# A change to a kernel

A Trainium2 kernel in raw Bass. Each change is traced through the code before it is run; then its result is given, and at the end why.

## The inputs

From the reference program:

~~~python
kernel_name = 'mk_adj_preln_d4_adj_64_060e91'
~~~

The reference program's inputs, by name, type and shape:

~~~text
x: float32 [4096, 64]
adj: float32 [4096, 4096]
L0_gnn_W: float32 [64, 64]
L0_gnn_b: float32 [64]
L0_gnn_scale: float32 []
L0_gnn_Wq: float32 [64, 64]
L0_gnn_bq: float32 [64]
L0_gnn_scale_q: float32 []
L0_gnn_Wk: float32 [64, 64]
L0_gnn_bk: float32 [64]
L0_gnn_scale_k: float32 []
L0_gnn_att_bias: float32 []
L0_gnn_att_scale: float32 []
L1_gnn_weight: float32 [64, 64]
L1_gnn_bias: float32 [64]
L2_gnn_t: float32 [1]
L3_gnn_W: float32 [64, 128]
~~~

## The kernel

This version passes the check below. Parts that the changes do not touch are left out, as marked.

~~~python
from contextlib import ExitStack
import concourse.bass as bass
from concourse import mybir
F32 = mybir.dt.float32
F16 = mybir.dt.float16
BF16 = mybir.dt.bfloat16
F8 = mybir.dt.float8e4
I32 = mybir.dt.int32
I16 = mybir.dt.int16
ALU = mybir.AluOpType
ACT = mybir.ActivationFunctionType
AX = mybir.AxisListType
P = 128
LO = 2.0 ** 11
CUT = 100
BIAS = 127
EPS = 1e-5
TINY = 1e-8
FLT_MAX = 3.4028235e38
RSQRT_SEED = float(0x5F3759DF)
NC_ = P + 2 * 64 + 2
def gnn_program(nc, x_in, adj_in, w0_in, wqk_in, scalars_in, w1_in, w3h_in, w3n_in, consts_in, rank_in, out):
    N, D = x_in.shape
    T = N // P
    CH = 512
    CT = CH // P
    C = N // CH
    HALF = T // 2
    assert D == 64 and T == 32 and C == 8
    ctx = ExitStack()
    with ctx:
        def sb(name, shape, dt):
            return ctx.enter_context(nc.sbuf_tensor(name, shape, dt))
        def sem(name):
            return ctx.enter_context(nc.semaphore(name))
        adj8 = sb("adj8", [P, C, T, CH], F8)
        x = sb("x", [P, T, D], F32)
        feat = sb("feat", [P, T, D], F32)
        keys = sb("keys", [P, 2, N], F16)
        queries = sb("queries", [P, N], F16)
        att = sb("att", [P, 3, 2 * CH], F32)
        scratch = sb("scratch", [P, 5632], F32)
        consts = sb("consts", [P, NC_], F32)
        w0 = sb("w0", [D + 1, D], F32)
        wqk = sb("wqk", [D + 1, 2 * D], F32)
        c1 = sb("c1", [P, D], F32)
        c3 = sb("c3", [P, D], F32)
        w3h = sb("w3h", [D, D], F32)
        scal_row = sb("scal_row", [1, 5 + D], F32)
        ones_row = sb("ones_row", [1, P], F32)
        scal = sb("scal", [P, 5 + D], F32)
        exps = sb("exps", [P, 3], F32)
        zscale = sb("zscale", [P, 1], F32)
        zbias = sb("zbias", [P, 1], F32)
        warm = sb("warm", [P, 1], F32)
        ident16 = sb("ident16", [P, P], F16)
        rank_w = sb("rank_w", [P, P], BF16)
        carry_w = sb("carry_w", [P, P], BF16)
        st = sb("st", [P, 6, HALF], F32)
        stlq = sb("stlq", [P, 6 * 2 * 16], F32)
        stp = sb("stp", [P, 6, CT], F32)
        ident = consts[:, 0:P]
        c2 = consts[:, P:P + D]
        both = consts[:, P + D:P + 2 * D]
        hilo1, hilo3 = consts[:, NC_ - 2:NC_ - 1], consts[:, NC_ - 1:NC_]
        GT = HALF
        QT = 8
        turned = scratch[:, 0:4096].rearrange("p (r n) -> p r n", r=2)
        pair_rows = [scratch[:, at:at + 5 * D // 2 * QT].bitcast(F16).rearrange("p (t w) -> p t w", t=QT)
                     for at in (4096, 0)]
        rank_f32 = scratch[:, 4096:4352]
        stl = scratch[:, 5376:5568].rearrange("p (k t) -> p k t", k=6)
        stq = stlq[:, :].rearrange("p (k r t) -> p k r t", k=6, r=2)
        pairs_a = scratch[:, 0:2048].bitcast(F16).rearrange("p (t w) -> p t w", t=T)
        sums = scratch[:, 2048:4096].rearrange("p (r n) -> p r n", r=4)
        ysb = scratch[:, 4096:5120].rearrange("p (r t d) -> p r t d", r=4, t=CT)
        tmp_p = scratch[:, 5120:5632].rearrange("p (r t d) -> p r t d", r=2, t=CT)
        pairs_b = queries[:, :].rearrange("p (t w) -> p t w", t=T)
        rdeg = keys[:, :, :].rearrange("p a n -> p (a n)").bitcast(F32)
        att_bytes = att[:, :, :].rearrange("p r n -> p (r n)")
        NW = 8
        weights = att_bytes[:, 0:NW * CH // 2].bitcast(BF16).rearrange("p (r n) -> p r n", r=NW)
        weight_bits = att_bytes[:, 0:NW * CH // 2].bitcast(I16).rearrange("p (r n) -> p r n", r=NW)
        LATE = 2
        late = adj8[:, 0:LATE, :, :].rearrange("p c b n -> p (c b n)").bitcast(F32)\
            .rearrange("p (r n) -> p r n", n=QT * P)
        squares = late[:, 0:3, :]
        qk_rows = [late[:, 3 + r, :].rearrange("p (t w) -> p t w", t=QT) for r in range(2)]
        tmp_v = att_bytes[:, 2048:2560].rearrange("p (r t d) -> p r t d", r=2, t=CT)
        h_turned = att_bytes[:, 0:2 * CH].rearrange("p (r n) -> p r n", r=2)
        ps = ctx.enter_context(nc.psum_tensor("ps", [P, 8, CH], F32))
        ps_flat = ps[:, :, :].rearrange("p b n -> p (b n)")
        ps16 = ps_flat.bitcast(F16).rearrange("p (b n) -> p b n", b=8)
        x_loaded = [sem(f"x_loaded{g}") for g in range(2)]
        small_loaded = sem("small_loaded")
        scal_loaded = sem("scal_loaded")
        consts_loaded = sem("consts_loaded")
        warmed = sem("warmed")
        adj_loaded = [[sem(f"adj_loaded{c}_{h}") for h in range(2)] for c in range(C)]
        consts_cast = sem("consts_cast")
        ones_set = sem("ones_set")
        scal_spread = sem("scal_spread")
        scal_copied = sem("scal_copied")
        exps_ready = sem("exps_ready")
        z_params = sem("z_params")
        dve_step = sem("dve_step")
# ... lines 107 to 109 left out
        qk_summed = sem("qk_summed")
# ... lines 111 to 115 left out
        h_ready = sem("h_ready")
        h_turned_ps = sem("h_turned_ps")
        h_turned_sb = sem("h_turned_sb")
        lin_ready = sem("lin_ready")
        lin_acted = sem("lin_acted")
        feat_ready = sem("feat_ready")
        f_turned_ps = sem("f_turned_ps")
        f_turned_sb = sem("f_turned_sb")
        qk_ready = sem("qk_ready")
        qk_acted = sem("qk_acted")
# ... lines 126 to 149 left out
        def chunk_tiles(c):
            return slice(c * CT, (c + 1) * CT)
        L0_CHUNKS = list(range(C))[::-1]
        STEPS = T // 2
        WIDE = STEPS + 2
# ... lines 155 to 158 left out
        Z_BANK = [(0, 4)[n % 2] if n < WIDE else (0, 4, 2)[(n - WIDE) % 3] for n in range(len(L0))]
        SUM_BANK = [2] + [6 + i % 2 for i in range(1, C)]
        ROUND = C // 2
        L1 = [(r, b, r * ROUND + q) for r in range(2) for b in range(T)[::-1] for q in range(ROUND)]
        LAG = 2
        SUM_LAG = 6
        Y_LAG = SUM_LAG + 2
        def ends_chunk(n):
            return L1[n][2] if 0 <= n < len(L1) and L1[n][1] == 0 else None
        OPEN = 6
        AHEAD = 8
        QK_POOL = [1, 3]
        BY_DVE = {0: [], 1: [4, 5, 6], 2: [0, 1, 3, 4, 6, 7]}
        BY_POOL = {0: L0_CHUNKS, 1: [0, 1, 2, 3, 7], 2: [2, 5]}
        def wait_updated(eng, layer, chunks):
            for by, done in ((BY_DVE[layer], node_dve[layer]), (BY_POOL[layer], node_pool[layer])):
                last = max([by.index(c) + 1 for c in chunks if c in by], default=0)
                if last:
                    eng.wait_ge(done, last)
        def chain(eng, counter):
            n = [0]
            def do(ins):
                n[0] += 1
                ins.then_inc(counter, 1)
                eng.wait_ge(counter, n[0])
            return do
        def rsqrt(eng, do, y, v, t, vh):
            do(eng.tensor_scalar(y.bitcast(I32), v.bitcast(I32), -0.5, RSQRT_SEED, ALU.mult, ALU.add))
            do(eng.tensor_scalar(vh, v, -0.5, 1.0, ALU.mult, ALU.mult))
            for _ in range(3):
                do(eng.tensor_tensor(t, y, y, ALU.mult))
                do(eng.tensor_tensor(t, t, vh, ALU.mult))
                if eng is gpsimd:
                    do(eng.tensor_scalar(t, t, 1.0, 1.5, ALU.mult, ALU.add))
                    do(eng.tensor_tensor(y, y, t, ALU.mult))
                else:
                    do(eng.scalar_tensor_tensor(y, t, 1.5, y, ALU.add, ALU.mult))
        def lorentz_factor(eng, do, S, scale_times, done):
            scale_times(eng, do, S)
            do(eng.tensor_tensor(S[2], S[0], S[0], ALU.mult))
            do(eng.tensor_scalar(S[2], S[2], 1.0, -1.0, ALU.mult, ALU.add))
            do(eng.tensor_scalar(S[1], S[1], FLT_MAX, TINY, ALU.min, ALU.max))
            do(eng.tensor_tensor(S[1], S[1], S[2], ALU.mult))
            rsqrt(eng, do, S[3], S[1], S[4], S[5])
            eng.tensor_tensor(S[3], S[3], S[2], ALU.mult).then_inc(done, 1)
        def feature_times(eng, do, S):
            do(eng.tensor_scalar(S[0], S[0], exps[:, 0:1], 1.1, ALU.mult, ALU.add))
        def qk_times(eng, do, S):
            times = S[0].rearrange("p (t s) -> p t s", s=2)
            do(eng.tensor_tensor(times, times, exps[:, 1:3].unsqueeze(1).to_broadcast([P, QT, 2]), ALU.mult))
            do(eng.tensor_scalar(S[0], S[0], 1.0, 1.1, ALU.mult, ALU.add))
        def qk_stats(u):
            return [stq[:, k, u % 2, :] for k in range(6)]
        def row_sum(eng, do, total, v, work):
            if eng is not gpsimd:
                do(eng.tensor_reduce(total, v, AX.X, ALU.add))
                return
            width = D // 2
            do(eng.tensor_tensor(work[:, :, 0:width], v[:, :, 0:width], v[:, :, width:D], ALU.add))
            while width > 2:
                width //= 2
                do(eng.tensor_tensor(work[:, :, 0:width], work[:, :, 0:width], work[:, :, width:2 * width], ALU.add))
            do(eng.tensor_tensor(total, work[:, :, 0], work[:, :, 1], ALU.add))
        def spread(v, n):
            return v.unsqueeze(2).to_broadcast([P, v.shape[1], n])
        def node_update(eng, do, layer, c, y, s, tmp, pairs, done):
            on_dve = eng is not gpsimd
            tiles = chunk_tiles(c)
            X, H = x[:, tiles, :], feat[:, tiles, :]
# ... lines 228 to 271 left out
            if layer == 0:
                do(eng.tensor_tensor(X, X, scal[:, 5:5 + D].unsqueeze(1).to_broadcast([P, CT, D]), ALU.add))
            eng.tensor_scalar(lo, a, LO, 1.0, ALU.mult, ALU.mult).then_inc(done, 1)
            eng.wait_ge(done, (BY_DVE if on_dve else BY_POOL)[layer].index(c) + 1)
        gpsimd = nc.gpsimd
        block = ctx.enter_context(nc.Block())
        @block.sync
        def _(sp):
            xr = x_in.rearrange("(t p) d -> p t d", p=P)
            for g in (1, 0):
                sp.dma_start(x[:, g * GT:(g + 1) * GT, :], xr[:, g * GT:(g + 1) * GT, :]).then_inc(x_loaded[g], 16)
            for dst, src in ((w0, w0_in), (wqk, wqk_in), (rank_f32, rank_in), (c1, w1_in),
                             (w3h, w3h_in), (c3, w3n_in)):
                sp.dma_start(dst[:, :], src).then_inc(small_loaded, 16)
            outr = out.rearrange("(t p) d -> p t d", p=P)
            for c in range(C):
                sp.wait_ge(out_ready, c + 1)
                sp.dma_start(outr[:, chunk_tiles(c), :], x[:, chunk_tiles(c), :]).then_inc(out_stored, 16)
            sp.wait_ge(out_stored, 16 * C)
        @block.gpsimd
        def _(pool):
            def load(chunks):
                for c in chunks:
                    for h in (1, 0):
                        dst = adj8[:, c, h * HALF:(h + 1) * HALF, :].rearrange("p b n -> p (b n)")
                        src = adj_in[:, c, h * HALF * CH:(h + 1) * HALF * CH]
                        pool.dma_start(dst, src, max_dma_last_dim=2048).then_inc(adj_loaded[c][h], 16)
            load(L0_CHUNKS[:-LATE])
            assert pool is gpsimd
            do = chain(pool, pool_step)
            pool.wait_ge(exps_ready, 1)
            for u in QK_POOL:
                pool.wait_ge(qk_summed, u + 1)
                lorentz_factor(pool, do, qk_stats(u), qk_times, qk_factor_pool)
            pool.wait_ge(pairs_stored, 3 * T // QT)
            load(L0_CHUNKS[-LATE:])
            for layer, pairs in ((0, pairs_a), (1, pairs_b), (2, pairs_a)):
                for c in BY_POOL[layer]:
                    n = L0_CHUNKS.index(c) if layer == 0 else c
                    pool.wait_ge(y_copied[layer], n + 1)
                    node_update(pool, do, layer, c, ysb[:, n % 4], stp, tmp_p, pairs, node_pool[layer])
        @block.scalar
        def _(act):
            act.dma_start(scal_row[:, :], scalars_in).then_inc(scal_loaded, 16)
            act.dma_start(consts[:, :], consts_in).then_inc(consts_loaded, 16)
            act.wait_ge(scal_spread, 1)
            act.activation(scal[:, :], ps[:, 7, 0:5 + D], ACT.Copy).then_inc(scal_copied, 1)
            act.wait_ge(scal_copied, 1)
            act.activation(exps[:, :], scal[:, 0:3], ACT.Exp).then_inc(exps_ready, 1)
            act.wait_ge(exps_ready, 1)
            act.activation(warm[:, :], scal[:, 0:1], ACT.Sigmoid).then_inc(warmed, 1)
            for g in range(2):
                act.wait_ge(ln_centred, g + 1)
                for q in range(2):
                    tiles = slice((1 - g) * GT + q * QT, (1 - g) * GT + (q + 1) * QT)
                    act.activation(squares[:, g, q * QT * D:(q + 1) * QT * D].rearrange("p (t d) -> p t d", d=D),
                                   feat[:, tiles, :], ACT.Square).then_inc(ln_squares, 1)
            def turned_to_sb(u, ps_sem, sb_sem):
                act.wait_ge(ps_sem, u + 1)
                act.activation(turned[0:D, u // 2, (u % 2) * QT * P:(u % 2 + 1) * QT * P],
                               ps_flat[0:D, (u % 2) * QT * P:(u % 2 + 1) * QT * P], ACT.Copy).then_inc(sb_sem, 1)
            def lorentz_inputs(view, sq, times, ready, n, acted):
                act.wait_ge(ready, n + 1)
                act.activation(times, view[..., 0], ACT.Sigmoid).then_inc(acted, 1)
                act.activation(sq, view, ACT.Square).then_inc(acted, 1)
            def feat_inputs(g):
                lin = ps_flat[:, (4 + 2 * g) * CH:(6 + 2 * g) * CH].rearrange("p (t d) -> p t d", d=D)
                lorentz_inputs(lin, squares[:, (2 + g) % 3, :].rearrange("p (t d) -> p t d", d=D),
                               stl[:, 0, g * GT:(g + 1) * GT], lin_ready, 2 * g + 1, lin_acted)
            def qk_inputs(u):
                if u >= 2:
                    act.wait_ge(qk_rows_ready, u - 1)
                lin = ps_flat[:, (4 + 2 * (u % 2)) * CH:(6 + 2 * (u % 2)) * CH]
                lorentz_inputs(lin.rearrange("p (t s d) -> p t s d", s=2, d=D),
                               squares[:, (u + 1) % 2, :].rearrange("p (t s d) -> p t s d", s=2, d=D),
                               stq[:, 0, u % 2, :].rearrange("p (t s) -> p t s", s=2),
                               qk_ready, u, qk_acted)
            def high_halves(u):
                act.wait_ge(qk_rows_ready, u + 1)
                if u >= 2:
                    act.wait_ge(pairs_turned, 3 * (u - 1))
                rows = pair_rows[u % 2]
                act.activation(rows[:, :, D:2 * D], qk_rows[u % 2][:, :, D:2 * D], ACT.Copy).then_inc(high_ready, 1)
                act.activation(rows[:, :, 3 * D:4 * D], qk_rows[u % 2][:, :, 0:D], ACT.Copy).then_inc(high_ready, 1)
            def store_pairs(u, pieces=(0, 1, 2)):
                tiles = (1 - u // 2) * GT + u % 2 * QT
                cols = slice(tiles * P, (tiles + QT) * P)
                for m in pieces:
                    dst = (keys[:, 0, cols], keys[:, 1, cols], queries[:, cols])[m]
                    act.wait_ge(pairs_turned, 3 * u + m + 1)
                    act.activation(dst, ps16[:, m if u < 2 else 3, :], ACT.Copy).then_inc(pairs_stored, 1)
            for u in range(2):
                turned_to_sb(u, h_turned_ps, h_turned_sb)
# ... lines 365 to 380 left out
            for n in range(len(L0) + 5):
# ... lines 382 to 395 left out
                if n >= STEPS and n % STEPS == 2 or n == len(L0) + 2:
                    i = (n - 3) // STEPS
                    act.wait_ge(att_used, (i + 1) * STEPS)
                    act.activation(sums[:, i % 4, :], ps[:, SUM_BANK[i], :], ACT.Copy).then_inc(sum_copied[0], 1)
                if n >= STEPS and n % STEPS == 4 or n == len(L0) + 4:
                    i = (n - 5) // STEPS
# ... lines 402 to 404 left out
                    act.activation(ysb[:, i % 4], ps[:, 6 + i % 2, 0:CT * D].rearrange("p (t d) -> p t d", d=D),
                                   ACT.Copy).then_inc(y_copied[0], 1)
            for s in range(len(L1) + Y_LAG + 1):
                if s < len(L1) and s % 2 == 0:
# ... lines 409 to 414 left out
                if c is not None:
                    act.wait_ge(weight_used, s - SUM_LAG + 1)
                    act.activation(sums[:, c % 4, :], ps[:, 4 + c % ROUND, :], ACT.Copy).then_inc(sum_copied[1], 1)
                c = ends_chunk(s - Y_LAG)
                if c is not None:
# ... lines 420 to 424 left out
                    act.activation(ysb[:, c % 4], ps[:, 4 + c % ROUND, 0:CT * D].rearrange("p (t d) -> p t d", d=D),
                                   ACT.Copy).then_inc(y_copied[1], 1)
            for c in range(C):
                act.wait_ge(sum_ready[2], c + 1)
                act.activation(sums[:, c % 4, :], ps[:, c % OPEN, :], ACT.Copy).then_inc(sum_copied[2], 1)
                act.wait_ge(y_ready[2], c + 1)
                if c < 4:
# ... lines 432 to 434 left out
                act.activation(ysb[:, c % 4], ps[:, 6 + c % 2, 0:CT * D].rearrange("p (t d) -> p t d", d=D),
                               ACT.Copy).then_inc(y_copied[2], 1)
            for c in range(C):
                act.wait_ge(h3_turned_ps, c + 1)
                if c >= 2:
                    act.wait_ge(y_ready[3], c - 1)
                act.activation(h_turned[0:D, c % 2, :], ps[0:D, 6, :], ACT.Copy).then_inc(h3_turned_sb, 1)
        @block.tensor
        def _(pe):
            pe.wait_ge(scal_loaded, 16)
            pe.wait_ge(ones_set, 1)
            pe.matmul(ps[:, 7, 0:5 + D], ones_row[:, :], scal_row[:, :], start=True, stop=True).then_inc(scal_spread, 1)
            pe.wait_ge(scal_copied, 1)
            def turn(u, ready, ps_sem, free_sem, n):
                pe.wait_ge(ready, u // 2 + 1)
                if n:
                    pe.wait_ge(free_sem, n)
                for t in range(QT):
                    at = u % 2 * QT + t
                    last = pe.transpose(ps_flat[0:D, at * P:(at + 1) * P], feat[:, (1 - u // 2) * GT + at, :], ident)
                last.then_inc(ps_sem, 1)
            def linear(u):
                pe.wait_ge(h_turned_sb, u + 1)
                for t in range(QT):
                    at = u % 2 * QT + t
                    last = pe.matmul(ps[:, 4 + u, t * D:(t + 1) * D], turned[0:D + 1, u // 2, at * P:(at + 1) * P],
                                     w0[:, :], start=t == 0, stop=True, skip_group_check=True)
                last.then_inc(lin_ready, 1)
            def linear_qk(u):
                pe.wait_ge(f_turned_sb, u + 1)
                if u < 2:
                    pe.wait_ge(feat_ready, u + 1)
                else:
                    pe.wait_ge(qk_rows_ready, u - 1)
                for t in range(QT):
                    b = 4 + 2 * (u % 2) + t // 4
                    last = pe.matmul(ps[:, b, (t % 4) * P:(t % 4 + 1) * P],
                                     turned[0:D + 1, u // 2, (u % 2 * QT + t) * P:(u % 2 * QT + t + 1) * P],
                                     wqk[:, :], start=t % 4 == 0, stop=True, skip_group_check=True)
                last.then_inc(qk_ready, 1)
            def turn_pairs(u, pieces=(0, 1, 2)):
                pe.wait_ge(qk_pairs, u + 1)
                if u == 0:
                    pe.wait_ge(f_turned_sb, 4)
                for m in pieces:
                    if u:
                        pe.wait_ge(pairs_stored, 3 * u + m if u >= 2 else m + 1)
                    at = (D, 0, 3 * D)[m]
                    for t in range(QT):
                        last = pe.transpose(ps16[:, m if u < 2 else 3, t * P:(t + 1) * P],
                                            pair_rows[u % 2][:, t, at:at + P], ident16[:, :])
                    last.then_inc(pairs_turned, 1)
            pe.wait_ge(consts_loaded, 16)
            turn(0, h_ready, h_turned_ps, None, 0)
            turn(1, h_ready, h_turned_ps, None, 0)
            pe.wait_ge(small_loaded, 16 * 6)
            pe.wait_ge(ones_set, 3)
            linear(0)
            linear(1)
            turn(2, h_ready, h_turned_ps, h_turned_sb, 1)
            turn(3, h_ready, h_turned_ps, h_turned_sb, 2)
            linear(2)
            linear(3)
            turn(0, feat_ready, f_turned_ps, h_turned_sb, 3)
            turn(1, feat_ready, f_turned_ps, h_turned_sb, 4)
            linear_qk(0)
            turn(2, feat_ready, f_turned_ps, f_turned_sb, 1)
            turn(3, feat_ready, f_turned_ps, f_turned_sb, 2)
            linear_qk(1)
            linear_qk(2)
            turn_pairs(0)
            linear_qk(3)
            turn_pairs(1)
            def combine(layer, c, slot, bank):
                pe.wait_ge(sum_copied[layer], c + 1)
                for t in range(CT):
                    y = ps[:, bank, t * D:(t + 1) * D]
                    w = {0: both, 1: c1[:, :], 2: c2, 3: c3[:, :]}[layer]
                    last = pe.matmul(y, sums[:, slot, t * P:(t + 1) * P], w, start=t == 0, stop=layer != 3,
                                     skip_group_check=True)
                    if layer == 3:
                        last = pe.matmul(y, h_turned[0:D, c % 2, t * P:(t + 1) * P], w3h[:, :], start=False,
                                         stop=True, skip_group_check=True)
                last.then_inc(y_ready[layer], 1)
            for n in range(len(L0) + LAG + 4):
                if n < len(L0):
                    c, k = L0[n]
                    if n == 0:
                        pe.wait_ge(pairs_stored, 3 * 2)
                    elif n == 1:
                        pe.wait_ge(qk_rows_ready, 3)
                    elif Z_BANK[n] not in Z_BANK[:n]:
                        pe.wait_ge(sum_copied[0], 1)
                    else:
                        pe.wait_ge(att_ready, max(m for m in range(n) if Z_BANK[m] == Z_BANK[n]) + 1)
                    if n == STEPS // 2:
                        pe.wait_ge(pairs_stored, 3 * 4)
                    for h in range(2):
# ... lines 533 to 536 left out
                        last = pe.matmul(z, keys[:, 1, j], q, start=False, stop=True)
                    last.then_inc(z_ready, 1)
                if n in P_T2:
                    turn_pairs(2, [P_T2.index(n)])
                if n in P_T3:
                    turn_pairs(3, [P_T3.index(n)])
                if LAG <= n < len(L0) + LAG:
# ... lines 544 to 549 left out
                    for h in range(2):
                        last = pe.matmul(ps[h * D:(h + 1) * D, SUM_BANK[i], :], feat[:, 2 * k + h, :],
                                         att[:, m % 3, h * CH:(h + 1) * CH], start=first,
                                         stop=m % STEPS == STEPS - 1)
                    last.then_inc(att_used, 1)
                if n >= STEPS + LAG + 3 and (n - LAG - 3) % STEPS == 0 or n == len(L0) + LAG + 3:
                    combine(0, (n - LAG - 3) // STEPS - 1, ((n - LAG - 3) // STEPS - 1) % 4,
                            6 + ((n - LAG - 3) // STEPS - 1) % 2)
            def aggregate(layer, pairs, c, blocks, first, final):
                for b in blocks:
                    last = pe.matmul(ps[:, c % OPEN, :], pairs[:, b, :], adj8[:, c, b, :],
                                     start=first and b == blocks[0], stop=final and b == blocks[-1])
                if final:
                    last.then_inc(sum_ready[layer], 1)
            def chunk_blocks(a, b):
                return list(range(a * CT, b * CT))
            pe.wait_ge(consts_cast, 5)
            for s in range(len(L1) + Y_LAG):
                if s < len(L1):
# ... lines 569 to 573 left out
                    pe.matmul(ps[:, c % ROUND, :], rank_w[:, :], adj8[:, c, b, :], start=b == T - 1, stop=True,
                              skip_group_check=True).then_inc(rank_ready, 1)
                if LAG <= s < len(L1) + LAG:
                    n = s - LAG
# ... lines 578 to 581 left out
                    if b == 0:
                        last.then_inc(count_ready, 1)
                if s == len(L1) + SUM_LAG:
                    pe.wait_ge(deg_read, ROUND + 1)
                    wait_updated(pe, 1, range(0, AHEAD // CT))
                    aggregate(2, pairs_b, 0, range(AHEAD), True, False)
                if ends_chunk(s - Y_LAG) is not None:
                    c = ends_chunk(s - Y_LAG)
                    combine(1, c, c % 4, 4 + c % ROUND)
                if SUM_LAG <= s < len(L1) + SUM_LAG:
                    n = s - SUM_LAG
                    r, b, c = L1[n]
                    if r == 0 and b % CT == CT - 1:
                        wait_updated(pe, 0, [b // CT])
                    if r == 0 and b == T - 1:
                        pe.wait_ge(y_copied[0], C)
# ... lines 598 to 601 left out
            for layer, pairs in ((2, pairs_b), (3, pairs_a)):
# ... lines 603 to 619 left out
                for c in range(C + 1):
# ... lines 621 to 625 left out
                    if layer == 3 and c < C:
# ... lines 627 to 630 left out
                        for t in range(CT):
                            last = pe.transpose(ps[0:D, 6, t * P:(t + 1) * P], feat[:, c * CT + t, :], ident)
                        last.then_inc(h3_turned_ps, 1)
                    if c >= 1:
                        m = c - 1
# ... lines 636 to 642 left out
                                pe.wait_ge(out_ready, m)
                        combine(layer, m, m % 4, 7 if layer == 3 else 6 + m % 2)
        @block.vector
        def _(dve):
            do = chain(dve, dve_step)
            dve.memset(ones_row[:, :], 1.0).then_inc(ones_set, 1)
            for r in range(2):
                dve.memset(turned[D:D + 1, r, :], 1.0).then_inc(ones_set, 1)
            def rows_of(g):
                tiles = slice((1 - g) * GT, (2 - g) * GT)
                return x[:, tiles, :], feat[:, tiles, :]
            def x_sum(g):
                dve.wait_ge(x_loaded[1 - g], 16)
                do(dve.tensor_reduce(stl[:, g, 0:GT], rows_of(g)[0], AX.X, ALU.add))
            def centre(g):
                X, H = rows_of(g)
                dve.scalar_tensor_tensor(H, spread(stl[:, g, 0:GT], D), -1.0 / D, X, ALU.mult, ALU.add)\
                   .then_inc(ln_centred, 1)
            def variance(g):
                dve.wait_ge(ln_squares, 2 * g + 2)
                sq = squares[:, g, :].rearrange("p (t d) -> p t d", d=D)
                do(dve.tensor_reduce(st[:, 2, :], sq, AX.X, ALU.add))
                do(dve.tensor_scalar(st[:, 2, :], st[:, 2, :], 1.0 / D, EPS, ALU.mult, ALU.add))
            def normalise(g):
                rsqrt(dve, do, st[:, 3, :], st[:, 2, :], st[:, 4, :], st[:, 5, :])
                H = rows_of(g)[1]
                dve.wait_ge(ln_centred, g + 1)
                dve.scalar_tensor_tensor(H, H, 0.0, spread(st[:, 3, :], D), ALU.max, ALU.mult)\
                   .then_inc(h_ready, 1)
            x_sum(0)
            centre(0)
# ... lines 674 to 676 left out
            normalise(0)
            dve.wait_ge(h_ready, 1)
            variance(1)
            normalise(1)
            dve.wait_ge(exps_ready, 1)
            do(dve.reciprocal(zscale[:, :], scal[:, 4:5]))
            do(dve.tensor_scalar(zscale[:, :], zscale[:, :], 2.0, None, ALU.mult))
            dve.tensor_tensor(zbias[:, :], zscale[:, :], scal[:, 3:4], ALU.add).then_inc(z_params, 1)
            dve.wait_ge(small_loaded, 16 * 6)
            dve.wait_ge(consts_loaded, 16)
            dve.tensor_copy(ident16[:, :], ident).then_inc(consts_cast, 1)
            dve.tensor_copy(rank_w[:, :], rank_f32[:, 0:P]).then_inc(consts_cast, 1)
            dve.tensor_copy(carry_w[:, :], rank_f32[:, P:2 * P]).then_inc(consts_cast, 1)
            dve.tensor_scalar(c1[:, :], c1[:, :], hilo1, None, ALU.mult).then_inc(consts_cast, 1)
            dve.tensor_scalar(c3[:, :], c3[:, :], hilo3, None, ALU.mult).then_inc(consts_cast, 1)
            def feature_stats(g):
                return [stl[:, k, g * GT:(g + 1) * GT] for k in range(6)]
            def sum_squares(g):
                sq = squares[:, (2 + g) % 3, :].rearrange("p (t d) -> p t d", d=D)
                dve.wait_ge(lin_acted, 2 * g + 2)
                do(dve.tensor_reduce(feature_stats(g)[1], sq[:, :, 1:D], AX.X, ALU.add))
                lorentz_factor(dve, do, feature_stats(g), feature_times, lin_factor)
                dve.wait_ge(lin_factor, g + 1)
            def features(g):
                lin = ps_flat[:, (4 + 2 * g) * CH:(6 + 2 * g) * CH].rearrange("p (t d) -> p t d", d=D)
                F = feat[:, (1 - g) * GT:(2 - g) * GT, :]
                dve.wait_ge(h_turned_ps, 2 * g + 2)
                do(dve.tensor_tensor(F, lin, spread(stl[:, 3, g * GT:(g + 1) * GT], D), ALU.mult))
                dve.tensor_copy(F[:, :, 0], stl[:, 0, g * GT:(g + 1) * GT]).then_inc(feat_ready, 1)
            def qk_sum_squares(u):
                sq = squares[:, (u + 1) % 2, :].rearrange("p (t s d) -> p t s d", s=2, d=D)
                dve.wait_ge(qk_acted, 2 * u + 2)
                dve.tensor_reduce(stq[:, 1, u % 2, :].rearrange("p (t s) -> p t s", s=2), sq[:, :, :, 1:D],
                                  AX.X, ALU.add).then_inc(qk_summed, 1)
            def queries_keys(u):
                lin = ps_flat[:, (4 + 2 * (u % 2)) * CH:(6 + 2 * (u % 2)) * CH]\
# ... lines 713 to 717 left out
                else:
                    lorentz_factor(dve, do, qk_stats(u), qk_times, qk_factor_dve)
                    dve.wait_ge(qk_factor_dve, u // 2 + 1)
                do(dve.tensor_tensor(rows, lin, factors.unsqueeze(3).to_broadcast([P, QT, 2, D]), ALU.mult))
                do(dve.tensor_scalar(rows[:, :, 0, 0], times[:, :, 0], -1.0, None, ALU.mult))
                dve.tensor_copy(rows[:, :, 1, 0], times[:, :, 1]).then_inc(qk_rows_ready, 1)
            def low_halves(u):
                klo, khi, klo2, qhi, qlo = (pair_rows[u % 2][:, :, m * D:(m + 1) * D] for m in range(5))
                dve.wait_ge(high_ready, 2 * u + 2)
                do(dve.tensor_tensor(klo, qk_rows[u % 2][:, :, D:2 * D], khi, ALU.subtract))
                do(dve.tensor_tensor(qlo, qk_rows[u % 2][:, :, 0:D], qhi, ALU.subtract))
                dve.tensor_copy(klo2, klo).then_inc(qk_pairs, 1)
            for g in range(2):
                sum_squares(g)
                features(g)
            qk_sum_squares(0)
# ... lines 734 to 757 left out
            for s in range(len(L1) + LAG):
# ... lines 759 to 765 left out
                if c is not None:
                    dve.wait_ge(count_ready, c + 1)
                    dve.tensor_scalar(rdeg[:, c * CH:(c + 1) * CH], ps[:, c % ROUND, :], -1.0 / P, 1.0, ALU.mult,
                                      ALU.max).then_inc(deg_read, 1)
                if s < len(L1) and s % 2 == 1 and L1[s][0] == 1:
                    w = ROUND * CH // (len(L1) // 4)
                    at = (s - len(L1) // 2) // 2 * w
                    dve.wait_ge(deg_read, ROUND)
                    dve.reciprocal(rdeg[:, at:at + w], rdeg[:, at:at + w]).then_inc(deg_ready, 1)
            for layer, pairs in ((1, pairs_b), (2, pairs_a)):
                for c in BY_DVE[layer]:
                    dve.wait_ge(y_copied[layer], c + 1)
                    node_update(dve, do, layer, c, ysb[:, c % 4], st[:, :, 0:CT], tmp_v, pairs, node_dve[layer])
                if layer == 1:
                    dve.wait_ge(deg_read, C)
                    dve.reciprocal(rdeg[:, ROUND * CH:C * CH], rdeg[:, ROUND * CH:C * CH]).then_inc(deg_ready, 1)
            for c in range(C + 1):
                if c < C:
# ... lines 784 to 791 left out
                if c >= 1:
                    m = c - 1
                    dve.wait_ge(y_ready[3], m + 1)
                    X = x[:, chunk_tiles(m), :]
                    dve.scalar_tensor_tensor(X, ps[:, 7, 0:CT * D].rearrange("p (t d) -> p t d", d=D), 0.0, X,
                                             ALU.max, ALU.add).then_inc(out_ready, 1)
def kernel(**inputs):
    import numpy as np
# ... lines 800 to 802 left out
    N, D = a["x"].shape
    T, C = N // 128, 8
    consts = np.zeros((128, NC_), np.float32)
    consts[:, 0:128] = np.eye(128)
    consts[:, 128:192] = np.concatenate([np.eye(D), np.eye(D) * 2.0 ** -11])
    j = np.arange(128)
    rank = 128.0 * (100.0 * np.eye(128) - (j[:, None] > j[None, :]))
    consts[:, 192:256] = np.concatenate([np.eye(D)] * 2)
    consts[:, 256] = np.where(j < D, 2.0 ** 27, 2.0 ** 16)
    consts[:, 257] = np.where(j < D, 1.0, 2.0 ** -11)
    W3 = a["L3_gnn_W"]
    arrays = {
        "x_in": np.ascontiguousarray(a["x"]),
        "adj_in": np.ascontiguousarray(
            a["adj"].T.reshape(T, 128, C, N // C).transpose(1, 2, 0, 3)).reshape(128, C, T * (N // C)),
        "w0_in": np.concatenate([a["L0_gnn_W"].T, a["L0_gnn_b"][None]]),
        "wqk_in": np.concatenate([
            np.concatenate([a["L0_gnn_Wq"].T, a["L0_gnn_bq"][None]]),
            np.concatenate([a["L0_gnn_Wk"].T, a["L0_gnn_bk"][None]])], axis=1),
        "scalars_in": np.concatenate([np.stack([a[k] for k in (
            "L0_gnn_scale", "L0_gnn_scale_q", "L0_gnn_scale_k", "L0_gnn_att_bias", "L0_gnn_att_scale")]),
            a["L1_gnn_bias"]])[None],
        "w1_in": np.concatenate([a["L1_gnn_weight"]] * 2),
        "w3h_in": np.ascontiguousarray(W3[:, :D].T),
        "w3n_in": np.concatenate([W3[:, D:].T] * 2),
        "consts_in": consts,
        "rank_in": np.concatenate([rank, -128.0 - rank], axis=1).astype(np.float32),
    }
    nc = bacc.Bacc("TRN2", target_bir_lowering=False, num_devices=1)
    args = [nc.dram_tensor(k, v.shape, mybir.dt.from_np(v.dtype), kind="ExternalInput").ap()
            for k, v in arrays.items()]
    out = nc.dram_tensor("out", (N, D), F32, kind="ExternalOutput").ap()
# ... lines 835 to 838 left out
~~~

## The check

Each version is built for the chip and then run in the instruction-level simulator with its race detector on. The run must end, and the outputs must be finite and agree with the reference within bounds. A version can fail by a data race, a semaphore race, a deadlock, NaN or inf, wrong values, a read of memory that it has not written, or a refusal by the build. The simulator fills memory that was never written with NaN and refuses most reads of bytes that still belong to an earlier tile.

## Change 1, to the kernel above

~~~diff
--- before.py
+++ after.py
@@ -19,7 +19,7 @@
 FLT_MAX = 3.4028235e38
 RSQRT_SEED = float(0x5F3759DF)
 NC_ = P + 2 * 64 + 2
-def gnn_program(nc, x_in, adj_in, w0_in, wqk_in, scalars_in, w1_in, w3h_in, w3n_in, consts_in, rank_in, out):
+def gnn_program(nc, x_in, adj_in, w0_in, wqk_in, biases_in, scalars_in, w1_in, w3h_in, w3n_in, consts_in, rank_in, out):
     N, D = x_in.shape
     T = N // P
     CH = 512
@@ -41,8 +41,6 @@
         att = sb("att", [P, 3, 2 * CH], F32)
         scratch = sb("scratch", [P, 5632], F32)
         consts = sb("consts", [P, NC_], F32)
-        w0 = sb("w0", [D + 1, D], F32)
-        wqk = sb("wqk", [D + 1, 2 * D], F32)
         c1 = sb("c1", [P, D], F32)
         c3 = sb("c3", [P, D], F32)
         w3h = sb("w3h", [D, D], F32)
@@ -65,9 +63,9 @@
         hilo1, hilo3 = consts[:, NC_ - 2:NC_ - 1], consts[:, NC_ - 1:NC_]
         GT = HALF
         QT = 8
-        turned = scratch[:, 0:4096].rearrange("p (r n) -> p r n", r=2)
         pair_rows = [scratch[:, at:at + 5 * D // 2 * QT].bitcast(F16).rearrange("p (t w) -> p t w", t=QT)
                      for at in (4096, 0)]
+        biases = scratch[0:1, 2048:2048 + 2 * CH].rearrange("p (b n) -> p b n", b=2)
         rank_f32 = scratch[:, 4096:4352]
         stl = scratch[:, 5376:5568].rearrange("p (k t) -> p k t", k=6)
         stq = stlq[:, :].rearrange("p (k r t) -> p k r t", k=6, r=2)
@@ -85,6 +83,9 @@
         late = adj8[:, 0:LATE, :, :].rearrange("p c b n -> p (c b n)").bitcast(F32)\
             .rearrange("p (r n) -> p r n", n=QT * P)
         squares = late[:, 0:3, :]
+        turned = late[:, 5:7, :].rearrange("p r (h n) -> p (r h) n", h=2)
+        w0 = late[:, 7, 0:2 * D]
+        wqk = late[:, 7, 2 * D:6 * D]
         qk_rows = [late[:, 3 + r, :].rearrange("p (t w) -> p t w", t=QT) for r in range(2)]
         tmp_v = att_bytes[:, 2048:2560].rearrange("p (r t d) -> p r t d", r=2, t=CT)
         h_turned = att_bytes[:, 0:2 * CH].rearrange("p (r n) -> p r n", r=2)
@@ -95,6 +96,7 @@
         small_loaded = sem("small_loaded")
         scal_loaded = sem("scal_loaded")
         consts_loaded = sem("consts_loaded")
+        biases_loaded = sem("biases_loaded")
         warmed = sem("warmed")
         adj_loaded = [[sem(f"adj_loaded{c}_{h}") for h in range(2)] for c in range(C)]
         consts_cast = sem("consts_cast")
@@ -177,13 +179,14 @@
                     eng.wait_ge(done, last)
         def chain(eng, counter):
             n = [0]
-            def do(ins):
+            def do(ins, later=False):
                 n[0] += 1
                 ins.then_inc(counter, 1)
-                eng.wait_ge(counter, n[0])
+                if not later:
+                    eng.wait_ge(counter, n[0])
             return do
         def rsqrt(eng, do, y, v, t, vh):
-            do(eng.tensor_scalar(y.bitcast(I32), v.bitcast(I32), -0.5, RSQRT_SEED, ALU.mult, ALU.add))
+            do(eng.tensor_scalar(y.bitcast(I32), v.bitcast(I32), -0.5, RSQRT_SEED, ALU.mult, ALU.add), later=True)
             do(eng.tensor_scalar(vh, v, -0.5, 1.0, ALU.mult, ALU.mult))
             for _ in range(3):
                 do(eng.tensor_tensor(t, y, y, ALU.mult))
@@ -194,10 +197,10 @@
                 else:
                     do(eng.scalar_tensor_tensor(y, t, 1.5, y, ALU.add, ALU.mult))
         def lorentz_factor(eng, do, S, scale_times, done):
+            do(eng.tensor_scalar(S[1], S[1], FLT_MAX, TINY, ALU.min, ALU.max), later=True)
             scale_times(eng, do, S)
             do(eng.tensor_tensor(S[2], S[0], S[0], ALU.mult))
             do(eng.tensor_scalar(S[2], S[2], 1.0, -1.0, ALU.mult, ALU.add))
-            do(eng.tensor_scalar(S[1], S[1], FLT_MAX, TINY, ALU.min, ALU.max))
             do(eng.tensor_tensor(S[1], S[1], S[2], ALU.mult))
             rsqrt(eng, do, S[3], S[1], S[4], S[5])
             eng.tensor_tensor(S[3], S[3], S[2], ALU.mult).then_inc(done, 1)
@@ -280,9 +283,9 @@
             xr = x_in.rearrange("(t p) d -> p t d", p=P)
             for g in (1, 0):
                 sp.dma_start(x[:, g * GT:(g + 1) * GT, :], xr[:, g * GT:(g + 1) * GT, :]).then_inc(x_loaded[g], 16)
-            for dst, src in ((w0, w0_in), (wqk, wqk_in), (rank_f32, rank_in), (c1, w1_in),
-                             (w3h, w3h_in), (c3, w3n_in)):
-                sp.dma_start(dst[:, :], src).then_inc(small_loaded, 16)
+            for dst, src in ((w0, w0_in), (wqk, wqk_in), (rank_f32, rank_in), (c1[:, :], w1_in),
+                             (w3h[:, :], w3h_in), (c3[:, :], w3n_in)):
+                sp.dma_start(dst, src).then_inc(small_loaded, 16)
             outr = out.rearrange("(t p) d -> p t d", p=P)
             for c in range(C):
                 sp.wait_ge(out_ready, c + 1)
@@ -313,6 +316,7 @@
         @block.scalar
         def _(act):
             act.dma_start(scal_row[:, :], scalars_in).then_inc(scal_loaded, 16)
+            act.dma_start(biases[:, :, :], biases_in).then_inc(biases_loaded, 16)
             act.dma_start(consts[:, :], consts_in).then_inc(consts_loaded, 16)
             act.wait_ge(scal_spread, 1)
             act.activation(scal[:, :], ps[:, 7, 0:5 + D], ACT.Copy).then_inc(scal_copied, 1)
@@ -328,8 +332,7 @@
                                    feat[:, tiles, :], ACT.Square).then_inc(ln_squares, 1)
             def turned_to_sb(u, ps_sem, sb_sem):
                 act.wait_ge(ps_sem, u + 1)
-                act.activation(turned[0:D, u // 2, (u % 2) * QT * P:(u % 2 + 1) * QT * P],
-                               ps_flat[0:D, (u % 2) * QT * P:(u % 2 + 1) * QT * P], ACT.Copy).then_inc(sb_sem, 1)
+                act.activation(turned[:, u, :], ps[:, u, :], ACT.Copy).then_inc(sb_sem, 1)
             def lorentz_inputs(view, sq, times, ready, n, acted):
                 act.wait_ge(ready, n + 1)
                 act.activation(times, view[..., 0], ACT.Sigmoid).then_inc(acted, 1)
@@ -449,28 +452,33 @@
                 pe.wait_ge(ready, u // 2 + 1)
                 if n:
                     pe.wait_ge(free_sem, n)
-                for t in range(QT):
-                    at = u % 2 * QT + t
-                    last = pe.transpose(ps_flat[0:D, at * P:(at + 1) * P], feat[:, (1 - u // 2) * GT + at, :], ident)
+                tile = (1 - u // 2) * GT + u % 2 * QT
+                for t in range(0, QT, 2):
+                    last = pe.transpose(ps[:, u, t * D:(t + 2) * D],
+                                        feat[:, tile + t:tile + t + 2, :].rearrange("p t d -> p (t d)"), ident)
                 last.then_inc(ps_sem, 1)
+            def bias(bank, which):
+                return pe.matmul(ps[:, bank, :], ones_row[:, :], biases[:, which, :], start=True, stop=False,
+                                 skip_group_check=True)
             def linear(u):
                 pe.wait_ge(h_turned_sb, u + 1)
-                for t in range(QT):
-                    at = u % 2 * QT + t
-                    last = pe.matmul(ps[:, 4 + u, t * D:(t + 1) * D], turned[0:D + 1, u // 2, at * P:(at + 1) * P],
-                                     w0[:, :], start=t == 0, stop=True, skip_group_check=True)
+                for t in range(0, QT, 2):
+                    last = pe.matmul(ps[:, 4 + u, t * D:(t + 2) * D], turned[:, u, t * D:(t + 2) * D],
+                                     w0, start=False, stop=True, skip_group_check=True)
                 last.then_inc(lin_ready, 1)
-            def linear_qk(u):
-                pe.wait_ge(f_turned_sb, u + 1)
+            def bias_qk(u):
                 if u < 2:
                     pe.wait_ge(feat_ready, u + 1)
                 else:
                     pe.wait_ge(qk_rows_ready, u - 1)
-                for t in range(QT):
-                    b = 4 + 2 * (u % 2) + t // 4
-                    last = pe.matmul(ps[:, b, (t % 4) * P:(t % 4 + 1) * P],
-                                     turned[0:D + 1, u // 2, (u % 2 * QT + t) * P:(u % 2 * QT + t + 1) * P],
-                                     wqk[:, :], start=t % 4 == 0, stop=True, skip_group_check=True)
+                for h in range(2):
+                    bias(4 + 2 * (u % 2) + h, 1)
+            def linear_qk(u):
+                pe.wait_ge(f_turned_sb, u + 1)
+                for t in range(0, QT, 2):
+                    last = pe.matmul(ps[:, 4 + 2 * (u % 2) + t // 4, t % 4 * P:(t % 4 + 2) * P],
+                                     turned[:, u, t * D:(t + 2) * D], wqk, start=False, stop=True,
+                                     skip_group_check=True)
                 last.then_inc(qk_ready, 1)
             def turn_pairs(u, pieces=(0, 1, 2)):
                 pe.wait_ge(qk_pairs, u + 1)
@@ -484,37 +492,40 @@
                         last = pe.transpose(ps16[:, m if u < 2 else 3, t * P:(t + 1) * P],
                                             pair_rows[u % 2][:, t, at:at + P], ident16[:, :])
                     last.then_inc(pairs_turned, 1)
+            pe.wait_ge(biases_loaded, 16)
+            for u in range(4):
+                bias(4 + u, 0)
             pe.wait_ge(consts_loaded, 16)
-            turn(0, h_ready, h_turned_ps, None, 0)
-            turn(1, h_ready, h_turned_ps, None, 0)
+            for u in (0, 1):
+                turn(u, h_ready, h_turned_ps, None, 0)
             pe.wait_ge(small_loaded, 16 * 6)
-            pe.wait_ge(ones_set, 3)
             linear(0)
             linear(1)
-            turn(2, h_ready, h_turned_ps, h_turned_sb, 1)
-            turn(3, h_ready, h_turned_ps, h_turned_sb, 2)
+            for u in (2, 3):
+                turn(u, h_ready, h_turned_ps, None, 0)
             linear(2)
             linear(3)
-            turn(0, feat_ready, f_turned_ps, h_turned_sb, 3)
-            turn(1, feat_ready, f_turned_ps, h_turned_sb, 4)
-            linear_qk(0)
-            turn(2, feat_ready, f_turned_ps, f_turned_sb, 1)
-            turn(3, feat_ready, f_turned_ps, f_turned_sb, 2)
-            linear_qk(1)
+            for g in range(2):
+                for u in (2 * g, 2 * g + 1):
+                    turn(u, feat_ready, f_turned_ps, h_turned_sb, u + 1)
+                bias_qk(g)
+                linear_qk(g)
+            bias_qk(2)
             linear_qk(2)
             turn_pairs(0)
+            bias_qk(3)
             linear_qk(3)
             turn_pairs(1)
             def combine(layer, c, slot, bank):
+                if layer == 3:
+                    for t in range(CT):
+                        pe.matmul(ps[:, bank, t * D:(t + 1) * D], h_turned[0:D, c % 2, t * P:(t + 1) * P], w3h[:, :],
+                                  start=t == 0, stop=False, skip_group_check=True)
+                w = {0: both, 1: c1[:, :], 2: c2, 3: c3[:, :]}[layer]
                 pe.wait_ge(sum_copied[layer], c + 1)
                 for t in range(CT):
-                    y = ps[:, bank, t * D:(t + 1) * D]
-                    w = {0: both, 1: c1[:, :], 2: c2, 3: c3[:, :]}[layer]
-                    last = pe.matmul(y, sums[:, slot, t * P:(t + 1) * P], w, start=t == 0, stop=layer != 3,
-                                     skip_group_check=True)
-                    if layer == 3:
-                        last = pe.matmul(y, h_turned[0:D, c % 2, t * P:(t + 1) * P], w3h[:, :], start=False,
-                                         stop=True, skip_group_check=True)
+                    last = pe.matmul(ps[:, bank, t * D:(t + 1) * D], sums[:, slot, t * P:(t + 1) * P], w,
+                                     start=layer != 3 and t == 0, stop=True, skip_group_check=True)
                 last.then_inc(y_ready[layer], 1)
             for n in range(len(L0) + LAG + 4):
                 if n < len(L0):
@@ -646,8 +657,6 @@
         def _(dve):
             do = chain(dve, dve_step)
             dve.memset(ones_row[:, :], 1.0).then_inc(ones_set, 1)
-            for r in range(2):
-                dve.memset(turned[D:D + 1, r, :], 1.0).then_inc(ones_set, 1)
             def rows_of(g):
                 tiles = slice((1 - g) * GT, (2 - g) * GT)
                 return x[:, tiles, :], feat[:, tiles, :]
@@ -724,7 +733,7 @@
             def low_halves(u):
                 klo, khi, klo2, qhi, qlo = (pair_rows[u % 2][:, :, m * D:(m + 1) * D] for m in range(5))
                 dve.wait_ge(high_ready, 2 * u + 2)
-                do(dve.tensor_tensor(klo, qk_rows[u % 2][:, :, D:2 * D], khi, ALU.subtract))
+                do(dve.tensor_tensor(klo, qk_rows[u % 2][:, :, D:2 * D], khi, ALU.subtract), later=True)
                 do(dve.tensor_tensor(qlo, qk_rows[u % 2][:, :, 0:D], qhi, ALU.subtract))
                 dve.tensor_copy(klo2, klo).then_inc(qk_pairs, 1)
             for g in range(2):
@@ -810,15 +819,20 @@
     consts[:, 192:256] = np.concatenate([np.eye(D)] * 2)
     consts[:, 256] = np.where(j < D, 2.0 ** 27, 2.0 ** 16)
     consts[:, 257] = np.where(j < D, 1.0, 2.0 ** -11)
+    def twice(w):
+        both = np.zeros((2 * w.shape[0], 2 * w.shape[1]), w.dtype)
+        both[:w.shape[0], :w.shape[1]] = w
+        both[w.shape[0]:, w.shape[1]:] = w
+        return both
     W3 = a["L3_gnn_W"]
     arrays = {
         "x_in": np.ascontiguousarray(a["x"]),
         "adj_in": np.ascontiguousarray(
             a["adj"].T.reshape(T, 128, C, N // C).transpose(1, 2, 0, 3)).reshape(128, C, T * (N // C)),
-        "w0_in": np.concatenate([a["L0_gnn_W"].T, a["L0_gnn_b"][None]]),
-        "wqk_in": np.concatenate([
-            np.concatenate([a["L0_gnn_Wq"].T, a["L0_gnn_bq"][None]]),
-            np.concatenate([a["L0_gnn_Wk"].T, a["L0_gnn_bk"][None]])], axis=1),
+        "w0_in": twice(a["L0_gnn_W"].T),
+        "wqk_in": twice(np.concatenate([a["L0_gnn_Wq"].T, a["L0_gnn_Wk"].T], axis=1)),
+        "biases_in": np.stack([np.tile(a["L0_gnn_b"], 8),
+                               np.tile(np.concatenate([a["L0_gnn_bq"], a["L0_gnn_bk"]]), 4)])[None],
         "scalars_in": np.concatenate([np.stack([a[k] for k in (
             "L0_gnn_scale", "L0_gnn_scale_q", "L0_gnn_scale_k", "L0_gnn_att_bias", "L0_gnn_att_scale")]),
             a["L1_gnn_bias"]])[None],
~~~

### Trace

1. The diff, in order.
   - The signature gains `biases_in`.
   - The SBUF tensors `w0` and `wqk` are removed. `turned` leaves `scratch[:, 0:4096]`. `biases` becomes `scratch[0:1, 2048:3072]`.
   - `turned` becomes `late` rows 5 and 6 as four slots of 512. `w0` and `wqk` are columns 0:128 and 128:384 of `late` row 7.
   - A semaphore `biases_loaded` is added.
   - `do` gains `later=True`, which skips the wait. It is used in `rsqrt`, `lorentz_factor` (whose clamp of `S[1]` moves to the front) and `low_halves`.
   - The SP loads take APs, and ACT gets the bias DMA.
   - `turned_to_sb` copies bank u, and `turn` transposes two tiles at once.
   - `bias` and `bias_qk` are new. `linear` and `linear_qk` use doubled weights with `start=False`.
   - The PE prologue is reordered and the `ones_set` 3 wait goes. `combine` issues the layer 3 h part first.
   - The two memsets of row D go.
   - The host builds `twice(...)` and `biases_in`.

2. Memory in `late`. Chunks 0 and 1 hold 2*32*512 = 32768 bytes, which is 8192 F32, or eight rows of 1024. Squares use rows 0-2, `qk_rows` rows 3-4, `turned` rows 5-6 and the weights row 7. Nothing overlaps. The adjacency DMA for chunks 1 and 0 comes after `pool.wait_ge(pairs_stored, 3 * T // QT)`, that is 12. The twelfth store needs `turn_pairs(3)`, which needs the rows made from `linear_qk(3)`, so every read of `turned`, `w0` and `wqk` is over.

3. `biases` in scratch. `pair_rows` occupies 4096:5376 and 0:1280, `rank_f32` 4096:4352 and `stl` 5376:5568, none touching 2048:3072. `sums` does cover it, but its first write waits for `att_used` 16, which the PE raises after its last bias matmul. The host array is (1, 2, 512), since 64*8 and 128*4 are both 512. The dict order matches the signature. `pe.wait_ge(biases_loaded, 16)` precedes the first read.

4. Transpose and weights. For u=0, tile = 16, and t = 0, 2, 4, 6 fills bank 0 in four blocks of 128 columns. For u=3, tile = 8, bank 3. Each block has rows (tile parity, d), so the full 128 partitions are written and the copy `turned[:, u, :]` from `ps[:, u, :]` reads no unwritten bytes. The block-diagonal w0 is 128x128, giving tile t in the first 64 columns and t+1 in the next. For wqk, 128x256, t=6 lands in the second bank at 256:512, the last two tiles of eight. This matches the old layout.

5. Does the bias survive until the linear matmul? `bias(4 + u, 0)` writes banks 4-7 with `start=True`, after `pe.wait_ge(scal_copied, 1)` freed bank 7. The turns write banks 0-3 only. The Trainium skill's PSUM page says a matmul without `first_mm` adds where the bit is set, and the bias set all 512 columns. `linear(u)` therefore adds. For q/k, `bias_qk(0)` and `bias_qk(1)` wait for `feat_ready` 1 and 2, after `features` read the banks. `bias_qk(2)` and `bias_qk(3)` wait for `qk_rows_ready` 1 and 2. All four are ordered.

6. Reuse of banks 0-3 and of the `turned` slots. The feature turn u waits for `h_turned_sb` u+1, so bank u has been copied. ACT overwrites slot u after `f_turned_ps`, which follows `feat_ready`, which follows `lin_ready` 2 or 4, so `linear(u)` has read it. `turn_pairs(0)` waits for `f_turned_sb` 4. PE still meets its waits in an order its old program allowed, so no new cycle appears.

7. Removed memsets. `ones_set` now reaches 1, and the printed PE wait for 3 is gone. `ones_row` is covered by the wait for 1 ahead of every bias.

8. `later=True` in `rsqrt`. The first instruction reads v and writes y. The next reads v and writes vh, and waits for the full count n, which needs both increments. `t = y*y` comes after, closed on both DVE and Pool. In `low_halves`, klo and qlo are disjoint, and the count before `dve.tensor_copy(klo2, klo)` covers klo.

9. The moved clamp. Who wrote `S[1]`, and is that write waited for? In `sum_squares` the reduction is `do(dve.tensor_reduce(...))`, so it is waited for. On Pool, `pool.wait_ge(qk_summed, u + 1)` precedes the call. For u = 0 and 2 on DVE, the reduction in `qk_sum_squares` ends with `.then_inc(qk_summed, 1)` and no wait. `queries_keys` then calls `lorentz_factor(dve, do, qk_stats(u), ...)`.

10. Before the change that call opened with `qk_times` (two `do` instructions on `S[0]`, which ACT wrote), then two on `S[2]`, and only then the clamp. Each waited on `dve_step` from an instruction queued behind the reduction. Now the first DVE instruction of the call is `do(eng.tensor_scalar(S[1], S[1], FLT_MAX, TINY, ALU.min, ALU.max), later=True)`. It reads and rewrites `stq[:, 1, u % 2, :]`. The Trainium skill's VectorE page states that the DRAIN does not make a same-engine read-after-write safe without a semaphore.

11. Does anything else intervene for u=0? `qk_sum_squares(0)` follows `features(1)`. If `qk_sum_squares(1)` lies between, its wait is on `qk_acted` from ACT, which says nothing about DVE's first reduction. `low_halves(0)` needs `queries_keys(0)` first. Part of `queries_keys` and the lines after `qk_sum_squares(0)` are left out. No printed DVE line waits on `qk_summed`, and the diff adds none.

12. `combine` for layer 3. The first h matmul clears the bank's bits and writes at t=0, and t=1..3 overwrite where bits are clear. The sums matmuls then add with `start=False`. The bank 7 guard `pe.wait_ge(out_ready, m)` stands before the call. The sum is the same.

13. Operand checks. The bias matmul is K=1 against 512 fp32 columns, one bank. The fp32 transpose is 128x128 with `ident`. SBUF use falls.

14. Weighing. Layout, bias accumulation, aliasing and the counted waits close. What stays open is the clamp of `S[1]` for u=0, which by the printed lines reads the DVE reduction's output with no semaphore between them. The detector would be expected to report this read-after-write on `stq` before any output is compared. The doubt is an unseen wait on `qk_summed`. The forecast is a data race.

Verdict before the run: it fails with a data race (chance of passing: 36 in 100).

### Result

The version failed with a data race.

~~~text
RaceCondition: Single-core race (core 0)
READ(stlq) without proper synchronization with prior op WRITE(stlq) which is DVE instruction #82, but this READ is only synchronized with DVE instructions through #80.
Prior Instruction I-5884 : DVE TensorReduce wait:S[qk_acted]>=2 out=[dt.float32@stlq_set+32:[[192, 128], [1, 16]]] in=[dt.float32@adj8_set+1025:[[32768, 128], [64, 16], [1, 63]]] op=AluOpType.add axis=AxisListType.X  update:S[qk_summed]++1
Current Instruction I-5885 : DVE TensorScalarPtr out=[dt.float32@stlq_set+32:[[192, 128], [1, 16]]] in=[dt.float32@stlq_set+32:[[192, 128], [1, 16]], 340282350000000000000000000000000000000, 0.00000001] op0=AluOpType.min reverse0=False op1=AluOpType.max reverse1=False apply_transpose=False is_tensor_scalar_addr=False is_scalar_tensor_tensor=False is_tensor_tensor_scan=False negate_second_output=False  update:S[dve_step]++1
~~~

## Trying a fix

Steps 9 to 11 already found this: DVE TensorReduce I-5884, instruction #82 writing `stlq`, only increments `qk_summed`, while the moved clamp, I-5885, is synchronized through #80. The repair must make DVE wait for that count. Directly behind the reduction, it covers both u = 0 and u = 2.

~~~diff
--- before.py
+++ after.py
@@ -718,4 +718,5 @@
                 dve.tensor_reduce(stq[:, 1, u % 2, :].rearrange("p (t s) -> p t s", s=2), sq[:, :, :, 1:D],
                                   AX.X, ALU.add).then_inc(qk_summed, 1)
+                dve.wait_ge(qk_summed, u + 1)
             def queries_keys(u):
                 lin = ps_flat[:, (4 + 2 * (u % 2)) * CH:(6 + 2 * (u % 2)) * CH]\
~~~

The wait for `qk_summed` u + 1 completes the reduction before the clamp reads `S[1]`. Each later increment comes from DVE behind the wait, so no uncounted increment races with it, and the Pool waits keep their counts. The reduction depends only on `qk_acted`, so no cycle arises. What remains is a second fault that the early stop hid, in the bias accumulation, the aliased `late` rows or the reordered layer 3 `combine`; the printed orders there appear closed. Chance of passing: 85 in 100.

The patched version passed the check.

The run confirms that the wait on `qk_summed` closes the reported race; the patched version was not run on a chip. The patch cures the fault but orders more than needed: DVE also waits for u = 1 and 3, which `QK_POOL` gives to Pool. A wait before the printed DVE call of `lorentz_factor` would be narrower. "The repair must make DVE wait for that count" is too strong: before the change, `dve_step` waits gave the order.

## Why change 1 failed

The deciding rule is on the Trainium skill's VectorE page: the DRAIN does not make a same-engine read-after-write safe. In the passing kernel `scale_times` came first. Each `qk_times` instruction went through `do`, so DVE waited on an increment from an instruction queued after the reduction.

A chip would likely be harmed too. The page measured stale reads between adjacent DVE ops, though not in this exact form; not run here.

The trace in hindsight. Steps 9 to 11 decided it, and they hold. The result settles the doubt of step 11 over the left-out lines for u = 0: no wait stood between the two instructions. The message concerns u = 0 alone; the patched version waits for u = 2 as well. The guard quoted in step 12 stands among partly left-out lines. That the patched version passed agrees in the simulator with the closings of steps 2 to 8 and 12 to 13, and settles nothing about the chip.

To carry over. When an instruction is moved to the head of a shared helper, find who wrote its operand at every call site and whether a wait lies between. A reduction that signals only another engine may have been covered by the waits of the instructions that used to come first.
